# A change to a kernel

A Trainium2 kernel in raw Bass. Each change is traced through the code before it is run; then its result is given, and at the end why.

## The inputs

From the reference program:

~~~python
kernel_name = 'mk_macaron_d2_jaxref_r4_4fc705'
~~~

The reference program's inputs, by name, type and shape:

~~~text
L0_attn_x: float32 [4, 1024, 256]
L0_attn_Wqkv: float32 [768, 256]
L0_attn_bqkv: float32 [768]
L0_attn_Wpre: float32 [16, 16]
L0_attn_Wpost: float32 [16, 16]
L0_attn_Wout: float32 [256, 256]
L0_attn_bout: float32 [256]
L0_ffn_Wr: float32 [256, 8]
L0_ffn_br: float32 [8]
L0_ffn_W_up: float32 [4, 256, 682]
L0_ffn_b_up: float32 [4, 682]
L0_ffn_W_down: float32 [8, 682, 256]
L0_ffn_b_down: float32 [8, 256]
L1_attn_w_qkv: float32 [256, 768]
L1_attn_proj_matrix: float32 [16, 16, 64]
L1_attn_w_out: float32 [256, 256]
L1_attn_b_out: float32 [256]
L1_ffn_W_r: float32 [256, 256]
L1_ffn_W_k: float32 [256, 256]
L1_ffn_W_v: float32 [256, 256]
L1_ffn_mu_r: float32 [256]
L1_ffn_mu_k: float32 [256]
~~~

## The kernel

This version passes the check below. Parts that the changes do not touch are left out, as marked.

~~~python
import math
from contextlib import ExitStack, contextmanager
import concourse.bass as bass
from concourse import mybir
P = 128
ALU = mybir.AluOpType
ACT = mybir.ActivationFunctionType
F32 = mybir.dt.float32
BF16 = mybir.dt.bfloat16
I32 = mybir.dt.int32
AX_X = mybir.AxisListType.X
BATCH, SEQ, DIM = 4, 1024, 256
KC = DIM // P
TILES = BATCH * SEQ // P
CHUNK = 512
CT = CHUNK // P
# ... lines 17 to 30 left out
    def sem(n):
        taken.append(nc.alloc_semaphore(name=f"{name}_{n}"))
        return taken[-1]
# ... lines 34 to 37 left out
    def __init__(self, nc, g, sem, x_in=None):
# ... lines 39 to 72 left out
        sb = lambda n, s, d=F32: ctx.enter_context(nc.sbuf_tensor(n, s, d))
# ... lines 74 to 82 left out
        sem = ctx.enter_context(stage_semaphores(nc, "out"))
# ... lines 84 to 92 left out
def channel_mix(nc, g, name, w_r, w_k, w_v, mu_r, mu_k, x_in=None):
    with ExitStack() as ctx:
        sb = lambda n, s, d=F32: ctx.enter_context(nc.sbuf_tensor(f"{name}_{n}", s, d))
        ps = lambda n, s: ctx.enter_context(nc.psum_tensor(f"{name}_{n}", s, F32))
        sem = ctx.enter_context(stage_semaphores(nc, name))
# ... lines 98 to 104 left out
        gate = sb("gate", [P, CT, DIM])
# ... lines 106 to 108 left out
        psT = ps("psT", [P, KC, CHUNK])
# ... lines 110 to 144 left out
        def _(dve):
            def normalise(n):
                for t in range(CT):
                    tile = n * CT + t
                    last = nc.vector.tensor_scalar(
                        xn[:, t, :], g.x[:, bass.ds(tile, 1), :].rearrange("p a d -> p (a d)"),
                        g.aggr[:, bass.ds(tile, 1), 0], g.rstd[:, bass.ds(tile, 1)], ALU.subtract, ALU.mult)
# ... lines 152 to 159 left out
            def step(n, slot, left):
# ... lines 161 to 163 left out
                if left >= 2:
                    dve.wait_ge(transposed, n + 2)
                    normalise(n + 2)
                if left >= 1:
# ... lines 168 to 171 left out
                nc.vector.scalar_tensor_tensor(delta[:, slot], psV[:, :, :], 0.5, gate[:, :, :], ALU.mult, ALU.mult).then_inc(delta_ready, 1)
# ... lines 173 to 183 left out
        def _(pool):
            def difference(n, slot):
                pool.wait_ge(xT_ready, n + 2)
                pool.wait_ge(mixed_ready, n + 1)
                nc.gpsimd.tensor_tensor(diff[:, :, :], xT[:, slot, :, 1:CHUNK + 1], xT[:, slot, :, 0:CHUNK], ALU.subtract).then_inc(diff_ready, 1)
            def step(n, slot, left):
# ... lines 190 to 192 left out
                if left >= 1:
# ... lines 194 to 205 left out
        def _(act):
            def copy_transposed(n, slot):
                act.wait_ge(transposed, n + 1)
                act.wait_ge(mixed_ready, n + 1)
                if slot == 0:
                    nc.scalar.copy(xT[:, 1, :, 0:1], psT[:, :, CHUNK - 1:CHUNK])
                nc.scalar.copy(xT[:, slot, :, 1:CHUNK + 1], psT[:, :, :]).then_inc(xT_ready, 1)
            def step(n, slot, left):
                if left >= 1:
# ... lines 215 to 217 left out
                nc.scalar.activation(gate[:, :, :], psR[:, :, :], ACT.Sigmoid).then_inc(gate_ready, 1)
# ... lines 219 to 223 left out
        def _(pe):
            def transposes(n):
                pe.wait_ge(xn_ready, n + 1)
                pe.wait_ge(xT_ready, n + 1)
                for t in range(CT):
                    for c in range(KC):
                        last = nc.tensor.transpose(psT[:, c, t * P:(t + 1) * P], xn[:, t, c * P:(c + 1) * P], g.ident[:, :])
                last.then_inc(transposed, 1)
            def step(n, slot, left):
# ... lines 233 to 237 left out
                if left >= 1:
# ... lines 239 to 267 left out
def talking_heads(nc, g, x_dram, w_qkv, b_qkv, w_pre, w_post, w_post_all, w_out, b_out, cos, sin, same_token):
    with ExitStack() as ctx:
        sb = lambda n, s, d=F32: ctx.enter_context(nc.sbuf_tensor(f"at_{n}", s, d))
        ps = lambda n, s: ctx.enter_context(nc.psum_tensor(f"at_{n}", s, F32))
        sem = ctx.enter_context(stage_semaphores(nc, "at"))
# ... lines 273 to 320 left out
        psT = psO[:, :, :].rearrange("p c i -> p (c i)")
        const_in = sem("const_in")
# ... lines 323 to 368 left out
        def groups(eng, b, step):
            def quad(t, q, left=SLOTS, after_tile=False):
                for slot in range(SLOTS):
                    step(b, t, q * SLOTS + slot, slot, min(left + SLOTS - 1 - slot, SLOTS), after_tile)
# ... lines 373 to 383 left out
            quad(BT - 1, quads - 1, left=0)
        @block.sync
        def _(sp):
# ... lines 387 to 389 left out
            for dst, src in ((wqkv[:, :, :], w_qkv.rearrange("(c p) d -> p c d", p=P)),
# ... lines 391 to 396 left out
                sp.dma_start(dst, src).then_inc(const_in, 16)
            sp.wait_ge(wout_zero, 1)
            for q in range(4):
                own = slice(q * 32 + (q % 2) * HD, q * 32 + (q % 2) * HD + HD)
                sp.dma_start(wout[own], w_out[own]).then_inc(const_in, 16)
# ... lines 402 to 410 left out
        def _(dve):
# ... lines 412 to 415 left out
            def layer_norm(b):
# ... lines 417 to 426 left out
                for t in range(BT):
                    nc.vector.tensor_scalar(xn[:, t, :], x_next[:, t, :], aggr[:, t, 0:1], rstd[:, t:t + 1],
                                            ALU.subtract, ALU.mult).then_inc(xn_ready, 1)
# ... lines 430 to 432 left out
            dve.wait_ge(const_in, 16 * CONSTS)
# ... lines 434 to 445 left out
            nc.vector.scalar_tensor_tensor(wp_lo[:, :], flat_post, rescale[:, 0:1], wp_hi[:, :], ALU.mult, ALU.subtract).then_inc(const_ready, 1)
# ... lines 447 to 460 left out
            def low_p(n, slot):
                dve.wait_ge(p_hi_done, made(n))
                nc.vector.scalar_tensor_tensor(p_lo[:, slot, :], p_full[:, slot, :], rsum[:, slot:slot + 1],
                                               p_hi[:, slot, :], ALU.mult, ALU.subtract).then_inc(p_lo_done, 1)
            def step(b, t, k, slot, left, after_tile):
                n = b * GROUPS + t * TG + k
                ahead = (slot + 2) % SLOTS
                if left >= 2:
                    row_max(n + 2, ahead)
                if left >= 1:
                    low_p(n + 1, (slot + 1) % SLOTS)
                if left >= SLOTS:
                    high_q(b, t * TG + k + SLOTS, slot)
                if left >= 2:
                    row_sum(n + 2, ahead)
            with dve.Fori(0, BATCH) as b:
                def k_low(t):
                    m = b * BT + t
                    dve.wait_ge(qk_copied, m + 1)
                    cols = slice(t * P, (t + 1) * P)
                    nc.vector.tensor_tensor(k_lo[:, :, cols], psT[:, 256:512].rearrange("p (c i) -> p c i", c=KC),
                                            k_hi[:, :, cols].bitcast(F32), ALU.subtract).then_inc(qk_ready, 1)
                for t in range(BT):
# ... lines 484 to 498 left out
                    nc.vector.tensor_tensor(rot[:, :, 0, :], rot[:, :, 0, :], rope_a[:, :, 0, :], ALU.subtract).then_inc(rot_ready, 1)
# ... lines 500 to 522 left out
        def _(pool):
# ... lines 524 to 532 left out
            def build_q(b, k, slot):
# ... lines 534 to 539 left out
                nc.gpsimd.tensor_tensor(q_lo[:, slot], q_full[:, :, :, :].rearrange("p c g i -> p c (g i)"),
                                        q_hi[:, slot].bitcast(F32), ALU.subtract).then_inc(q_built, 1)
            def step(b, t, k, slot, left, after_tile):
                if left >= SLOTS - 1:
# ... lines 544 to 556 left out
        def _(act):
# ... lines 558 to 570 left out
            def copy_a(n, k, half):
                act.wait_ge(mixed_done, n * 2 + half + 1 + 2 * SLOTS)
                nc.scalar.copy(a[:, half * 4:half * 4 + 4, :, bass.ds(k * GI, GI)],
                               psM[:, half, :].rearrange("p (j g i) -> p j g i", j=4, g=HEADS)).then_inc(a_done, 1)
            def copy_o(b, t):
                act.wait_ge(o_done, b * BT + t + 1)
                nc.scalar.copy(oT[:, bass.ds(t, 1), :, :].rearrange("p a c i -> p (a c) i"), psO[:, :, :]).then_inc(oT_ready, 1)
            def step(b, t, k, slot, left, after_tile):
# ... lines 579 to 581 left out
                if left >= 2:
# ... lines 583 to 586 left out
            with act.Fori(0, BATCH) as b:
                def qk_copy(t):
                    m = b * BT + t
                    act.wait_ge(rot_transposed, m + 2)
                    cols = slice(t * P, (t + 1) * P)
                    nc.scalar.copy(qT[:, :, cols], psT[:, 0:256].rearrange("p (c i) -> p c i", c=KC))
                    kps = psT[:, 256:512].rearrange("p (c i) -> p c i", c=KC)
                    nc.scalar.copy(k_bf[:, :, cols], kps)
                    nc.scalar.copy(k_hi[:, :, cols], kps).then_inc(qk_copied, 1)
                def xn_copy(t):
                    m = b * BT + t
                    act.wait_ge(xn_transposed, m + 1)
                    nc.scalar.copy(xnT[:, t % 2], psM[:, t % 2, 0:DIM].rearrange("p (c i) -> p c i", c=KC)).then_inc(xnT_ready, 1)
# ... lines 600 to 612 left out
        def _(pe):
# ... lines 614 to 617 left out
            def logits(n, slot):
                pe.wait_ge(q_built, made(n))
                pe.wait_ge(exp_done, n - 1 + SLOTS)
                for half in range(2):
                    keys = slice(half * 512, half * 512 + 512)
                    k = 0
                    for c in range(KC):
                        for left, right in ((q_hi, k_hi), (q_hi, k_lo), (q_lo, k_bf)):
                            last = nc.tensor.matmul(psL[:, slot % 2, keys], left[:, slot, c, :], right[:, c, keys], start=k == 0, stop=k == 5)
                            k += 1
                last.then_inc(logits_done, 1)
            def mix(n, slot):
                pe.wait_ge(p_lo_done, made(n))
                for half in range(2):
                    pe.wait_ge(a_done, free2(n * 2 + half))
                    for j in range(4):
                        keys = slice(half * 512 + j * P, half * 512 + (j + 1) * P)
# ... lines 635 to 651 left out
            def step(b, t, k, slot, left, after_tile):
                n = b * GROUPS + t * TG + k
                if left >= 2:
# ... lines 655 to 658 left out
            with pe.Fori(0, BATCH) as b:
                def qk_transpose(t):
# ... lines 661 to 667 left out
                    for c in range(2 * KC):
                        last = nc.tensor.transpose(psT[:, c * P:(c + 1) * P], flat[:, c * P:(c + 1) * P], g.ident[:, :])
# ... lines 670 to 714 left out
def linear_attention(nc, g, name, w_qkv, proj, w_out, b_out):
    with ExitStack() as ctx:
        sb = lambda n, s, d=F32: ctx.enter_context(nc.sbuf_tensor(f"{name}_{n}", s, d))
        ps = lambda n, s: ctx.enter_context(nc.psum_tensor(f"{name}_{n}", s, F32))
        sem = ctx.enter_context(stage_semaphores(nc, name))
# ... lines 720 to 741 left out
        psT = ps("psT", [P, KC, CHUNK])
        psQ = ps("psQ", [P, 2, CHUNK])
        psF = ps("psF", [P, FS, CHUNK])
        const_in = sem("const_in")
# ... lines 746 to 781 left out
        def _(sp):
            sp.dma_start(wqkv[:, :, :], w_qkv.rearrange("(c p) d -> p c d", p=P)).then_inc(const_in, 16)
            sp.dma_start(wout[:, :, :], w_out.rearrange("(c p) d -> p c d", p=P)).then_inc(const_in, 16)
            sp.dma_start(bout[:, :], b_out.partition_broadcast(P)).then_inc(const_in, 16)
# ... lines 786 to 795 left out
        def _(dve):
            def layer_norm(b):
                for k in range(BT):
                    t = b * BT + k
                    last = nc.vector.tensor_scalar(
                        xn[:, k, :], g.x[:, bass.ds(t, 1), :].rearrange("p a d -> p (a d)"),
                        g.aggr[:, bass.ds(t, 1), 0], g.rstd[:, bass.ds(t, 1)], ALU.subtract, ALU.mult)
# ... lines 803 to 844 left out
            dve.wait_ge(const_in, 16 * 3)
# ... lines 846 to 869 left out
        def _(act):
# ... lines 871 to 875 left out
            def copy_kvT(b, half):
                act.wait_ge(kvT_done, b * 2 + (half + 1))
                nc.scalar.copy(kvT[0:QUAD * V1, 2 * half:2 * half + 2, :], psQ[0:QUAD * V1, half, :].rearrange("p (g f) -> p g f", g=2)).then_inc(kvT_ready, 1)
                act.wait_ge(kvT_ready, b * 2 + (half + 1))
                act.sem_inc(slot_free[half], 1)
            def copy_qkv(b, h):
                act.wait_ge(transposed, b * HB + (h + 1))
                nc.scalar.copy(xT[:, :, :], psT[:, :, :]).then_inc(xT_ready, 1)
                act.wait_ge(xT_ready, b * HB + (h + 1))
                act.sem_inc(psT_free, 1)
                for k in range(6):
# ... lines 887 to 895 left out
                    nc.scalar.copy(into, source).then_inc(qkv_ready, 1)
                    act.wait_ge(qkv_ready, b * QKV_UNITS + (u + 1))
                    act.sem_inc(slot_free[u % 2], 1)
            def copy_kv(b):
                act.wait_ge(kv_transposed, b + 1)
                for m in range(2):
                    rows, cols = slice(m * FEAT, (m + 1) * FEAT), slice(m * HD, (m + 1) * HD)
                    for k in range(2):
                        lo = (2 * k + m) * V1
                        source = psT[rows, :, 0:4 * QUAD * V1].rearrange("p a (j v) -> p a j v", v=QUAD * V1)[:, :, k::2, :]
                        pick = lambda a: a[rows, :, cols].rearrange("p (a j) v -> p a j v", a=2)[:, :, k::2, :]
                        nc.scalar.copy(pick(kv), source[:, :, :, lo:lo + HD]).then_inc(kv_ready, 1)
                        nc.scalar.copy(pick(k_sum), source[:, :, :, lo + HD:lo + V1].broadcast_to([FEAT, 2, 2, HD])).then_inc(kv_ready, 1)
# ... lines 909 to 936 left out
        def _(pe):
# ... lines 938 to 948 left out
            def qkv(b, h, used):
# ... lines 950 to 952 left out
                for t in range(CT):
                    for c in range(KC):
                        last = nc.tensor.transpose(psT[:, c, t * P:(t + 1) * P], xn[:, h * CT + t, c * P:(c + 1) * P], g.ident[:, :])
# ... lines 956 to 969 left out
            def body(b, more):
# ... lines 971 to 985 left out
                for pair in range(PAIRS):
                    group, k = divmod(pair, 2)
                    lo = (pair % 4) * QUAD * V1
                    last = nc.tensor.transpose(psT[:, pair // 4, lo:lo + QUAD * V1], kvT[0:QUAD * V1, group, k * P:(k + 1) * P], g.ident[0:QUAD * V1, 0:QUAD * V1])
                last.then_inc(kv_transposed, 1)
                pe.wait_ge(kv_ready, b * 8 + 8)
                for o in range(O_UNITS):
                    h, c = divmod(o, KC)
                    pe.wait_ge(psF_free, b * F_USES + (UNITS + 2 * o + 2 if o else UNITS + FS))
                    for part, left in ((1, k_sum), (0, kv)):
                        for q in range(4):
                            last = nc.tensor.matmul(psF[q * 32:(q + 1) * 32, (UNITS + 2 * o + part) % FS, :], left[:, c * 4 + q, :],
# ... lines 998 to 1009 left out
            pe.wait_ge(const_in, 16 * 3)
# ... lines 1011 to 1014 left out
EXPERTS = 8
PER_GROUP = 2
FFN = int(DIM * 4 * (2.0 / 3.0))
FB = (FFN + P - 1) // P
FLAST = FFN - (FB - 1) * P
CAPACITY = TILES * P // EXPERTS
EC = CAPACITY // P
ROW = DIM + EXPERTS
BLOCKED = 4096.0
def route(nc, g, name, w_r, b_r, rows_dram, tri, seg, tok_p, tok_t, x_in, copies):
    with ExitStack() as ctx:
        sb = lambda n, s, d=F32: ctx.enter_context(nc.sbuf_tensor(f"{name}_{n}", s, d))
        ps = lambda n, s: ctx.enter_context(nc.psum_tensor(f"{name}_{n}", s, F32))
        sem = ctx.enter_context(stage_semaphores(nc, name))
# ... lines 1029 to 1051 left out
        before = sb("before", [P, 2, EXPERTS, TILES])
# ... lines 1053 to 1055 left out
        psT = ps("psT", [P, 2, 4, KC, P])
# ... lines 1057 to 1059 left out
        const_in = sem("const_in")
# ... lines 1061 to 1084 left out
        def _(sp):
            norm.load(sp)
            for dst, src in ((wr[:, :, :], w_r.rearrange("(c p) e -> p c e", p=P)), (br[:, :], b_r.partition_broadcast(P)),
# ... lines 1088 to 1090 left out
                sp.dma_start(dst, src).then_inc(const_in, 16)
# ... lines 1092 to 1100 left out
        def _(dve):
            norm.statistics(dve)
            dve.wait_ge(const_in, 16 * 6)
            nc.vector.tensor_copy(tri_bf[:, :], tri_sb[:, :]).then_inc(const_ready, 1)
            nc.vector.memset(ones_bf[:, :], 1.0).then_inc(const_ready, 1)
            with dve.Fori(0, TILES // 4) as i:
                for k in range(4):
                    t = i * 4 + k
                    last = nc.vector.tensor_scalar(
                        g.rows[:, bass.ds(t, 1), 0:DIM].rearrange("p a d -> p (a d)"),
                        g.x[:, bass.ds(t, 1), :].rearrange("p a d -> p (a d)"),
                        g.aggr[:, bass.ds(t, 1), 0], g.rstd[:, bass.ds(t, 1)], ALU.subtract, ALU.mult)
# ... lines 1113 to 1117 left out
            nc.vector.tensor_tensor(logit[:, :, :], logit[:, :, :], top[:, :].unsqueeze(2).broadcast_to([P, TILES, EXPERTS]), ALU.subtract).then_inc(shifted, 1)
# ... lines 1119 to 1128 left out
            def keep():
                link(nc.vector.scalar_tensor_tensor(kept[:, :], psC[:, 0:EXPERTS], float(CAPACITY), cand[:, :], ALU.is_ge, ALU.mult))
                link(nc.vector.tensor_tensor(thr[:, :], thr[:, :], kept[:, :], ALU.max))
            with nc.allow_low_precision(reason="counts of at most 32 are exact in bfloat16"):
# ... lines 1133 to 1147 left out
                link(nc.vector.scalar_tensor_tensor(thr[:, :], psC[:, 0:EXPERTS], float(CAPACITY), cand[:, :], ALU.is_ge, ALU.mult))
# ... lines 1149 to 1153 left out
            dve.wait_ge(prefix_done, 1)
            link(nc.vector.tensor_copy(flat(total[:, :, :, :]), psC[:, :]))
            dve.sem_inc(total_ready, 1)
            link(nc.vector.tensor_tensor_scan(flat(running[:, :, :, :]), segment[:, :], flat(total[:, :, :, :]), 0.0, ALU.mult, ALU.add))
            link(nc.vector.tensor_tensor(flat(before[:, :, :, :]), flat(running[:, :, :, :]), flat(total[:, :, :, :]), ALU.subtract))
            dve.wait_ge(prefix_done, 2)
            link(nc.vector.tensor_tensor(flat(before[:, :, :, :]), flat(before[:, :, :, :]), psC[:, :], ALU.add))
            link(nc.vector.tensor_tensor(before[:, 1], before[:, 1], running[:, 0, :, TILES - 1:TILES].broadcast_to([P, EXPERTS, TILES]), ALU.add))
            link(nc.vector.tensor_tensor(before[:, :, :, :], before[:, :, :, :], mask[:, :, :, :], ALU.mult))
            link(nc.vector.tensor_tensor(pos[:, :, :], before[:, 0], before[:, 1], ALU.add))
            link(nc.vector.tensor_tensor(hi[:, :, :], mask[:, 0], mask[:, 1], ALU.add))
            link(nc.vector.tensor_scalar(hi[:, :, :], hi[:, :, :], -BLOCKED, BLOCKED, ALU.mult, ALU.add))
            link(nc.vector.tensor_tensor(pos[:, :, :], pos[:, :, :], hi[:, :, :], ALU.add))
            link(nc.vector.tensor_scalar(hi[:, :, :], pos[:, :, :], float(P), None, ALU.is_ge))
            for k in range(2, EC):
                link(nc.vector.scalar_tensor_tensor(hi[:, :, :], pos[:, :, :], float(k * P), hi[:, :, :], ALU.is_ge, ALU.add))
            link(nc.vector.scalar_tensor_tensor(low[:, :, :], hi[:, :, :], -float(P), pos[:, :, :], ALU.mult, ALU.add))
            for k in range(EC):
                nc.vector.tensor_scalar(values[:, :, :, k, 0], hi[:, :, :], float(k), tokp[:, 0:1], ALU.is_equal, ALU.mult)
                nc.vector.scalar_tensor_tensor(values[:, :, :, k, 1], hi[:, :, :], float(k), tokt[:, :, :], ALU.is_equal, ALU.mult)
        @block.gpsimd
        def _(pool):
            norm.roots(pool)
        @block.scalar
        def _(act):
            def copy_tokens(n):
                act.wait_ge(transposed, n + 1)
                nc.scalar.copy(xT[:, n % 2], psT[:, n % 2]).then_inc(xT_ready, 1)
            copy_tokens(0)
            for n in range(TILES // 4):
                if n + 1 < TILES // 4:
                    copy_tokens(n + 1)
                act.wait_ge(by_expert_done, n + 1)
                if n >= 2:
                    act.wait_ge(routed, n - 1)
                nc.scalar.copy(by_expert[:, n % 2], psE[0:EXPERTS, n % 2]).then_inc(by_expert_ready, 1)
            act.wait_ge(shifted, 1)
            nc.scalar.activation(logit[:, :, :], logit[:, :, :], ACT.Exp).then_inc(exp_ready, 1)
        @block.tensor
        def _(pe):
            def transposes(n, slot):
                pe.wait_ge(xn_ready, n + 1)
                for k in range(4):
                    for c in range(KC):
                        last = nc.tensor.transpose(psT[:, slot, k, c, :], g.rows[:, n * 4 + k, c * P:(c + 1) * P], g.ident[:, :])
                last.then_inc(transposed, 1)
            def to_tokens(n):
                pe.wait_ge(by_expert_ready, n + 1)
                for k in range(4):
                    last = nc.tensor.transpose(psR[:, n * 4 + k, :], by_expert[:, n % 2, k, :], g.ident[0:EXPERTS, 0:EXPERTS])
                last.then_inc(routed, 1)
            pe.wait_ge(const_ready, 2)
            pe.wait_ge(copies_done, 1)
            transposes(0, 0)
            for n in range(TILES // 4):
                slot = n % 2
                if n + 1 < TILES // 4:
                    if n >= 1:
                        pe.wait_ge(xT_ready, n)
                    transposes(n + 1, 1 - slot)
                pe.wait_ge(xT_ready, n + 1)
                if n >= 2:
                    pe.wait_ge(by_expert_ready, n - 1)
                for c in range(KC):
                    last = nc.tensor.matmul(psE[0:EXPERTS, slot], wr[:, c, :], xT[:, slot, :, c, :], start=c == 0, stop=c == KC - 1)
                last.then_inc(by_expert_done, 1)
                if n >= 1:
                    to_tokens(n - 1)
            to_tokens(TILES // 4 - 1)
            for k in range(len(EXP_STEPS) + MANTISSA + 1):
                pe.wait_ge(counted, k + 1)
                nc.tensor.matmul(psC[:, 0:EXPERTS], ones_bf[:, :], count[:, :], start=True, stop=True).then_inc(summed, 1)
            pe.wait_ge(masks_ready, 2)
            flat = mask[:, :, :, :].rearrange("p m e t -> p (m e t)")
            nc.tensor.matmul(psC[:, :], ones_bf[:, :], flat, start=True, stop=True).then_inc(prefix_done, 1)
            pe.wait_ge(total_ready, 1)
            nc.tensor.matmul(psC[:, :], tri_bf[:, :], flat, start=True, stop=True).then_inc(prefix_done, 1)
def experts(nc, g, name, x_dram, rows_dram, w_up, b_up, w_down, b_down, iota128):
    with ExitStack() as ctx:
        sb = lambda n, s, d=F32: ctx.enter_context(nc.sbuf_tensor(f"{name}_{n}", s, d))
# ... lines 1234 to 1245 stand in the diff
        number = sb("number", [P, EXPERTS, EC, 2])
        index = sb("index", [P, EXPERTS, EC], I32)
        psI = ps("psI", [P, 2, 512])
        psT = ps("psT", [P, KC, CAPACITY])
        psU = ps("psU", [P, 2, CAPACITY])
        psD = ps("psD", [P, EC, DIM])
        const_in = sem("const_in")
        gathered = [sem(f"gathered{e}") for e in range(EXPERTS)]
        iota_in = sem("iota_in")
        onehot_ready = sem("onehot_ready")
        listed = sem("listed")
        number_ready = sem("number_ready")
        index_ready = sem("index_ready")
# ... lines 1259 to 1265 stand in the diff
        y_bias = sem("y_bias")
        y_ready = sem("y_ready")
        added = sem("added")
        block = ctx.enter_context(nc.Block())
        GROUPS_ = EXPERTS // PER_GROUP
        size = lambda f: P if f < FB - 1 else FLAST
        @block.sync
        def _(sp):
            full = (FB - 1) * P
            sp.dma_start(iota_row[:, :], iota128.partition_broadcast(P)).then_inc(iota_in, 16)
            sp.dma_start(bup[:, 0:FB - 1, :], b_up[0:full, :].rearrange("(f p) g -> p f g", p=P)).then_inc(const_in, 16)
            sp.dma_start(bup[0:FLAST, FB - 1, :], b_up[full:FFN, :]).then_inc(const_in, 16)
# ... lines 1278 to 1289 stand in the diff
        def _(pool):
            for e in range(EXPERTS):
                pool.wait_ge(index_ready, e + 1)
                for k in range(EC):
                    c = e * EC + k
                    nc.gpsimd.indirect_dma_start(
                        rows[:, c, :], None, rows_dram, bass.IndirectOffsetOnAxis(ap=index[:, e, k:k + 1], axis=0)).then_inc(gathered[e], 16)
            for e in range(EXPERTS):
                pool.wait_ge(y_ready, e + 1)
                if e:
                    pool.wait_ge(added, e * EC * 16)
                for k in range(EC):
                    c = e * EC + k
                    nc.gpsimd.indirect_dma_start(
                        x_dram, bass.IndirectOffsetOnAxis(ap=index[:, e, k:k + 1], axis=0), y[:, e % 2, k, :], None,
                        compute_op=ALU.add).then_inc(added, 16)
            pool.wait_ge(added, EXPERTS * EC * 16)
        @block.vector
        def _(dve):
            dve.wait_ge(iota_in, 16)
            def make_index(e):
                dve.wait_ge(listed, e + 1)
                nc.vector.tensor_copy(number[:, e], psI[:, e % 2, 0:EC * 2].rearrange("p (k v) -> p k v", v=2)).then_inc(number_ready, 1)
                dve.wait_ge(number_ready, e + 1)
                nc.vector.scalar_tensor_tensor(index[:, e, :], number[:, e, :, 1], float(P), number[:, e, :, 0],
                                               ALU.mult, ALU.add).then_inc(index_ready, 1)
            for e in range(EXPERTS):
                if e >= 2:
                    dve.wait_ge(listed, e - 1)
                nc.vector.tensor_tensor(onehot[:, e % 2], g.place[:, e, :].unsqueeze(2).broadcast_to([P, TILES, P]),
                                        iota_row[:, :].unsqueeze(1).broadcast_to([P, TILES, P]), ALU.is_equal).then_inc(onehot_ready, 1)
                if e == 0:
                    make_index(0)
                elif e >= 2:
# ... lines 1324 to 1330 stand in the diff
                    dve.wait_ge(added, (e - 1) * EC * 16)
                nc.vector.tensor_tensor(y[:, slot], psD[:, :, :], bdown[:, e, :].unsqueeze(1).broadcast_to([P, EC, DIM]), ALU.add).then_inc(y_bias, 1)
                dve.wait_ge(y_bias, e + 1)
                for k in range(EC):
# ... lines 1335 to 1353 stand in the diff
                pe.wait_ge(onehot_ready, e + 1)
                if e >= 2:
                    pe.wait_ge(number_ready, e - 1)
                for t in range(TILES):
                    last = nc.tensor.matmul(psI[:, e % 2, 0:EC * 2], onehot[:, e % 2, t, :],
                                            g.values[:, e, t].rearrange("p k v -> p (k v)"), start=t == 0, stop=t == TILES - 1)
                last.then_inc(listed, 1)
            def take(e):
                pe.wait_ge(gathered[e], EC * 16)
                if e:
                    pe.wait_ge(rowsT_ready, e)
                for k in range(EC):
                    for c in range(KC):
# ... lines 1367 to 1390 stand in the diff
            take(0)
            make_list(2)
            up(0)
            make_list(3)
            make_list(4)
            take(1)
            for e in range(EXPERTS):
                if e + 1 < EXPERTS:
                    up(e + 1)
                if e == 0:
                    for later in range(5, EXPERTS):
                        make_list(later)
                if e + 2 < EXPERTS:
                    take(e + 2)
                down(e)
def moe(nc, g, name, a, x_dram, x_from, rows_dram, copies=()):
    with ExitStack() as ctx:
        g.place = ctx.enter_context(nc.sbuf_tensor(f"{name}_place", [P, EXPERTS, TILES], F32))
        g.values = ctx.enter_context(nc.sbuf_tensor(f"{name}_values", [P, EXPERTS, TILES, EC, 2], BF16))
        with residual(nc, g, name), nc.sbuf_tensor(f"{name}_gather_rows", [P, TILES, ROW], F32) as g.rows:
            route(nc, g, f"{name}_r", a["Wr"], a["br"], rows_dram, a["tri"], a["seg"], a["tok_p"], a["tok_t"], x_from, copies)
        experts(nc, g, f"{name}_x", x_dram, rows_dram, a["W_up"], a["b_up"], a["W_down"], a["b_down"], a["iota"])
def program(nc, a, out):
    with ExitStack() as ctx:
        g = Common()
        g.ident = ctx.enter_context(nc.sbuf_tensor("ident", [P, P], F32))
        x_dram = nc.dram_tensor("x_scratch", [TILES * P, DIM], F32).ap()
        rows_dram = nc.dram_tensor("rows_scratch", [TILES * P, ROW], F32).ap()
        moe(nc, g, "moe1", a, x_dram, a["x"], rows_dram, ((g.ident[:, :], a["ident"]), (x_dram, a["x"])))
        talking_heads(nc, g, x_dram, a["Wqkv"], a["bqkv"], a["Wpre"], a["Wpost"], a["Wpost_all"], a["Wout"], a["bout"], a["cos"], a["sin"], a["same_token"])
        moe(nc, g, "moe2", a, x_dram, x_dram, rows_dram)
        with residual(nc, g, "last"):
            channel_mix(nc, g, "mix1", a["W_r"], a["W_k"], a["W_v"], a["mu_r"], a["mu_k"], x_dram)
            linear_attention(nc, g, "lin", a["w_qkv"], a["proj_matrix"], a["w_out"], a["b_out"])
            channel_mix(nc, g, "mix2", a["W_r"], a["W_k"], a["W_v"], a["mu_r"], a["mu_k"])
            store(nc, g, out)
def kernel(**inputs):
    import numpy as _np
    import concourse.bacc as _bacc
    from concourse import mybir as _mybir
    from concourse.bass_utils import run_bass_kernel_spmd as _run
    f32 = _np.float32
    w = {name: _np.asarray(value) for name, value in inputs.items()}
    inv = (1.0 / f32(10000.0) ** (_np.arange(0, HD, 2, dtype=f32) / f32(HD))).astype(f32)
    angle = (_np.arange(SEQ, dtype=f32)[:, None] * inv[None, :]).astype(f32).astype(_np.float64)
    arrays = {
        "x": w["L0_attn_x"].reshape(BATCH * SEQ, DIM),
        "Wqkv": w["L0_attn_Wqkv"].T,
        "bqkv": w["L0_attn_bqkv"],
        "Wpre": _np.repeat(w["L0_attn_Wpre"].T, HD, axis=0),
        "Wpost": _np.repeat(w["L0_attn_Wpost"].T, GI, axis=0),
        "Wpost_all": w["L0_attn_Wpost"].reshape(-1),
        "Wout": _np.repeat(w["L0_attn_Wout"].T.reshape(OC, HEADS // OC, 1, HD, DIM), 2, axis=2).reshape(OC, P, DIM).transpose(1, 0, 2),
        "bout": w["L0_attn_bout"],
        "cos": _np.cos(angle).astype(f32),
        "sin": _np.sin(angle).astype(f32),
        "same_token": _np.tile(_np.eye(GI, dtype=f32), (HEADS, HEADS)),
        "ident": _np.eye(P, dtype=f32),
        "Wr": w["L0_ffn_Wr"],
        "br": w["L0_ffn_br"],
        "W_up": w["L0_ffn_W_up"],
        "b_up": w["L0_ffn_b_up"].T,
        "W_down": w["L0_ffn_W_down"],
        "b_down": w["L0_ffn_b_down"].reshape(-1),
        "iota": _np.arange(P, dtype=f32),
        "tri": _np.triu(_np.ones((P, P), f32), 1),
        "seg": _np.tile((_np.arange(TILES) > 0).astype(f32), 2 * EXPERTS),
        "tok_p": _np.arange(P, dtype=f32)[:, None],
        "tok_t": _np.tile(_np.arange(TILES, dtype=f32), EXPERTS),
        "w_qkv": w["L1_attn_w_qkv"],
        "proj_matrix": w["L1_attn_proj_matrix"],
        "w_out": w["L1_attn_w_out"],
        "b_out": w["L1_attn_b_out"],
        "W_r": w["L1_ffn_W_r"].T,
        "W_k": w["L1_ffn_W_k"].T,
        "W_v": w["L1_ffn_W_v"].T,
        "mu_r": w["L1_ffn_mu_r"].reshape(KC, P).T,
        "mu_k": w["L1_ffn_mu_k"].reshape(KC, P).T,
    }
    nc = _bacc.Bacc("TRN2", target_bir_lowering=False, num_devices=1)
    feed, args = {}, {}
    for name, array in arrays.items():
        array = _np.ascontiguousarray(array)
        feed[f"in_{name}"] = array
        args[name] = nc.dram_tensor(f"in_{name}", array.shape, _mybir.dt.from_np(array.dtype), kind="ExternalInput").ap()
    out = nc.dram_tensor("out", (BATCH * SEQ, DIM), F32, kind="ExternalOutput").ap()
    program(nc, args, out)
    r = _run(nc, [feed], core_ids=[0])
    return r.results[0]["out"].reshape(BATCH, SEQ, DIM)
~~~

## The check

Each version is built for the chip and then run in the instruction-level simulator with its race detector on. The run must end, and the outputs must be finite and agree with the reference within bounds. A version can fail by a data race, a semaphore race, a deadlock, NaN or inf, wrong values, a read of memory that it has not written, or a refusal by the build. The simulator fills memory that was never written with NaN and refuses most reads of bytes that still belong to an earlier tile.

## Change 1, to the kernel above

~~~diff
--- before.py
+++ after.py
@@ -1234,12 +1234,19 @@
         ps = lambda n, s: ctx.enter_context(nc.psum_tensor(f"{name}_{n}", s, F32))
         sem = ctx.enter_context(stage_semaphores(nc, name))
         rows = sb("rows", [P, EXPERTS * EC, ROW])
-        rowsT = sb("rowsT", [P, KC, CAPACITY])
+        rowsT_hi = sb("rowsT_hi", [P, KC, CAPACITY], F32R)
+        rowsT_lo = sb("rowsT_lo", [P, KC, CAPACITY], F32R)
         wup = sb("wup", [P, KC, FFN])
         bup = sb("bup", [P, FB, EXPERTS // PER_GROUP])
+        wup_hi = sb("wup_hi", [P, KC, FFN], F32R)
+        wup_lo = sb("wup_lo", [P, KC, FFN], F32R)
         wdown = sb("wdown", [P, PER_GROUP, FB, DIM])
+        wdown_hi = sb("wdown_hi", [P, FB, DIM], F32R)
+        wdown_lo = sb("wdown_lo", [P, FB, DIM], F32R)
         bdown = sb("bdown", [P, EXPERTS, DIM])
-        hidden = sb("hidden", [P, 2, FB, CAPACITY])
+        hidden = sb("hidden", [P, 2, CAPACITY])
+        hidden_hi = sb("hidden_hi", [P, 2, FB, CAPACITY], F32R)
+        hidden_lo = sb("hidden_lo", [P, 2, FB, CAPACITY], F32R)
         y = sb("y", [P, 2, EC, DIM])
         iota_row = sb("iota_row", [P, P])
         onehot = sb("onehot", [P, 2, TILES, P], BF16)
@@ -1259,7 +1266,14 @@
         up_in = sem("up_in")
         down_in = [sem(f"down_in{m}") for m in range(PER_GROUP)]
         transposed = sem("transposed")
+        rowsT_high = sem("rowsT_high")
         rowsT_ready = sem("rowsT_ready")
+        up_high = sem("up_high")
+        up_ready = sem("up_ready")
+        down_high = sem("down_high")
+        down_ready = sem("down_ready")
+        hidden_high = sem("hidden_high")
+        hidden_split = sem("hidden_split")
         up_done = sem("up_done")
         hidden_ready = sem("hidden_ready")
         down_done = sem("down_done")
@@ -1278,12 +1292,12 @@
             sp.dma_start(bdown[:, :, :].rearrange("p e d -> p (e d)"), b_down.partition_broadcast(P)).then_inc(const_in, 16)
             for gr in range(GROUPS_):
                 if gr:
-                    sp.wait_ge(up_done, gr * PER_GROUP * FB)
+                    sp.wait_ge(up_ready, gr)
                 sp.dma_start(wup[:, :, :], w_up[gr].rearrange("(c p) f -> p c f", p=P)).then_inc(up_in, 16)
                 for m in range(PER_GROUP):
                     e = gr * PER_GROUP + m
                     if gr:
-                        sp.wait_ge(down_done, e - PER_GROUP + 1)
+                        sp.wait_ge(down_ready, e - PER_GROUP + 1)
                     sp.dma_start(wdown[:, m, 0:FB - 1, :], w_down[e, 0:full, :].rearrange("(f p) d -> p f d", p=P)).then_inc(down_in[m], 16)
                     sp.dma_start(wdown[0:FLAST, m, FB - 1, :], w_down[e, full:FFN, :]).then_inc(down_in[m], 16)
         @block.gpsimd
@@ -1324,7 +1338,30 @@
                     make_index(e - 1)
             make_index(EXPERTS - 1)
             dve.wait_ge(const_in, 48)
-            for e in range(EXPERTS):
+            def low_rows(e):
+                dve.wait_ge(rowsT_high, e + 1)
+                nc.vector.tensor_tensor(rowsT_lo[:, :, :], psT[:, :, :], rowsT_hi[:, :, :].bitcast(F32), ALU.subtract).then_inc(rowsT_ready, 1)
+            def low_up(gr):
+                dve.wait_ge(up_high, gr + 1)
+                nc.vector.tensor_tensor(wup_lo[:, :, :], wup[:, :, :], wup_hi[:, :, :].bitcast(F32), ALU.subtract).then_inc(up_ready, 1)
+            def low_down(e):
+                m = e % PER_GROUP
+                dve.wait_ge(down_high, e + 1)
+                nc.vector.tensor_tensor(wdown_lo[:, 0:FB - 1, :], wdown[:, m, 0:FB - 1, :], wdown_hi[:, 0:FB - 1, :].bitcast(F32), ALU.subtract)
+                nc.vector.tensor_tensor(wdown_lo[0:FLAST, FB - 1, :], wdown[0:FLAST, m, FB - 1, :],
+                                        wdown_hi[0:FLAST, FB - 1, :].bitcast(F32), ALU.subtract).then_inc(down_ready, 1)
+            def split_hidden(e):
+                for f in range(FB):
+                    n = e * FB + f
+                    dve.wait_ge(hidden_ready, n + 1)
+                    if e >= 2 and f == 0:
+                        dve.wait_ge(down_done, e - 1)
+                    part = slice(0, size(f))
+                    nc.vector.tensor_copy(hidden_hi[part, e % 2, f, :], hidden[part, n % 2, :]).then_inc(hidden_high, 1)
+                    dve.wait_ge(hidden_high, n + 1)
+                    nc.vector.tensor_tensor(hidden_lo[part, e % 2, f, :], hidden[part, n % 2, :],
+                                            hidden_hi[part, e % 2, f, :].bitcast(F32), ALU.subtract).then_inc(hidden_split, 1)
+            def finish(e):
                 slot = e % 2
                 dve.wait_ge(down_done, e + 1)
                 if e >= 2:
@@ -1335,19 +1372,63 @@
                     c = e * EC + k
                     last = nc.vector.tensor_scalar(y[:, slot, k, :], y[:, slot, k, :], rows[:, c, DIM + e:DIM + e + 1], 0.5, ALU.mult, ALU.mult)
                 last.then_inc(y_ready, 1)
+            low_up(0)
+            low_rows(0)
+            split_hidden(0)
+            low_down(0)
+            low_rows(1)
+            for e in range(EXPERTS):
+                if e + 1 < EXPERTS:
+                    split_hidden(e + 1)
+                if e + 2 < EXPERTS:
+                    if e % PER_GROUP == 0:
+                        low_up(e // PER_GROUP + 1)
+                    low_rows(e + 2)
+                finish(e)
+                if e + 1 < EXPERTS:
+                    low_down(e + 1)
         @block.scalar
         def _(act):
-            act.wait_ge(const_in, 48)
-            for e in range(EXPERTS):
+            def high_rows(e):
                 act.wait_ge(transposed, e + 1)
-                nc.scalar.copy(rowsT[:, :, :], psT[:, :, :]).then_inc(rowsT_ready, 1)
+                if e:
+                    act.wait_ge(up_done, e * FB)
+                nc.scalar.copy(rowsT_hi[:, :, :], psT[:, :, :]).then_inc(rowsT_high, 1)
+            def high_up(gr):
+                act.wait_ge(up_in, (gr + 1) * 16)
+                if gr:
+                    act.wait_ge(up_done, gr * PER_GROUP * FB)
+                nc.scalar.copy(wup_hi[:, :, :], wup[:, :, :]).then_inc(up_high, 1)
+            def high_down(e):
+                m = e % PER_GROUP
+                act.wait_ge(down_in[m], (e // PER_GROUP + 1) * 32)
+                if e:
+                    act.wait_ge(down_done, e)
+                nc.scalar.copy(wdown_hi[:, 0:FB - 1, :], wdown[:, m, 0:FB - 1, :])
+                nc.scalar.copy(wdown_hi[0:FLAST, FB - 1, :], wdown[0:FLAST, m, FB - 1, :]).then_inc(down_high, 1)
+            def gate(e):
                 for f in range(FB):
                     n = e * FB + f
                     act.wait_ge(up_done, n + 1)
-                    if e >= 2 and f == 0:
-                        act.wait_ge(down_done, e - 1)
-                    nc.scalar.activation(hidden[0:size(f), e % 2, f, :], psU[0:size(f), n % 2, :], ACT.Silu,
+                    if n >= 2:
+                        act.wait_ge(hidden_split, n - 1)
+                    nc.scalar.activation(hidden[0:size(f), n % 2, :], psU[0:size(f), n % 2, :], ACT.Silu,
                                          bias=bup[0:size(f), f, e // PER_GROUP:e // PER_GROUP + 1]).then_inc(hidden_ready, 1)
+            act.wait_ge(const_in, 48)
+            high_up(0)
+            high_rows(0)
+            gate(0)
+            high_down(0)
+            high_rows(1)
+            for e in range(EXPERTS):
+                if e + 1 < EXPERTS:
+                    gate(e + 1)
+                if e + 2 < EXPERTS:
+                    if e % PER_GROUP == 0:
+                        high_up(e // PER_GROUP + 1)
+                    high_rows(e + 2)
+                if e + 1 < EXPERTS:
+                    high_down(e + 1)
         @block.tensor
         def _(pe):
             def make_list(e):
@@ -1367,24 +1448,31 @@
                         last = nc.tensor.transpose(psT[:, c, k * P:(k + 1) * P], rows[:, e * EC + k, c * P:(c + 1) * P], g.ident[:, :])
                 last.then_inc(transposed, 1)
             def up(e):
-                pe.wait_ge(up_in, (e // PER_GROUP + 1) * 16)
+                pe.wait_ge(up_ready, e // PER_GROUP + 1)
                 pe.wait_ge(rowsT_ready, e + 1)
                 for f in range(FB):
                     n = e * FB + f
                     if n >= 2:
                         pe.wait_ge(hidden_ready, n - 1)
+                    k = 0
                     for c in range(KC):
-                        last = nc.tensor.matmul(psU[0:size(f), n % 2, :], wup[:, c, f * P:f * P + size(f)], rowsT[:, c, :], start=c == 0, stop=c == KC - 1)
+                        for left, right in ((wup_hi, rowsT_hi), (wup_lo, rowsT_hi), (wup_hi, rowsT_lo)):
+                            last = nc.tensor.matmul(psU[0:size(f), n % 2, :], left[:, c, f * P:f * P + size(f)], right[:, c, :], start=k == 0, stop=k == 3 * KC - 1)
+                            k += 1
                     last.then_inc(up_done, 1)
             def down(e):
-                pe.wait_ge(down_in[e % PER_GROUP], (e // PER_GROUP + 1) * 32)
-                pe.wait_ge(hidden_ready, (e + 1) * FB)
+                pe.wait_ge(down_ready, e + 1)
+                pe.wait_ge(hidden_split, (e + 1) * FB)
                 if e:
                     pe.wait_ge(y_ready, e)
                 for k in range(EC):
+                    i = 0
                     for f in range(FB):
-                        last = nc.tensor.matmul(psD[:, k, :], hidden[0:size(f), e % 2, f, k * P:(k + 1) * P], wdown[0:size(f), e % PER_GROUP, f, :],
-                                                start=f == 0, stop=f == FB - 1)
+                        part = slice(0, size(f))
+                        for left, right in ((hidden_hi, wdown_hi), (hidden_hi, wdown_lo), (hidden_lo, wdown_hi)):
+                            last = nc.tensor.matmul(psD[:, k, :], left[part, e % 2, f, k * P:(k + 1) * P], right[part, f, :],
+                                                    start=i == 0, stop=i == 3 * FB - 1)
+                            i += 1
                 last.then_inc(down_done, 1)
             make_list(0)
             make_list(1)
~~~

### Trace

1. Hunks, in order.
 - Buffers of `experts`: `rowsT` becomes `rowsT_hi`/`rowsT_lo`. `wup_hi/lo`, `wdown_hi/lo` and `hidden_hi/lo` are added in F32R. `hidden` shrinks to `[P, 2, CAPACITY]`.
 - Semaphores: `rowsT_high`, `up_high`, `up_ready`, `down_high`, `down_ready`, `hidden_high`, `hidden_split`.
 - Sync queue: reloads of `wup` and `wdown` wait on `up_ready` and `down_ready` instead of `up_done` and `down_done`.
 - Vector: new `low_rows`, `low_up`, `low_down`, `split_hidden`. The finishing loop becomes `finish(e)`. All of it is placed after the index phase.
 - Scalar: `high_rows`, `high_up`, `high_down`, `gate`, in a new order.
 - Tensor: `up` waits `up_ready` and issues three products per chunk. `down` waits `down_ready` and `hidden_split` and issues three products per block. The calling order of `make_list`, `take`, `up` and `down` is not changed.

2. Space. CAPACITY = 4096/8 = 512, EC = 4, FFN = 682, FB = 6, FLAST = 42. Bytes per partition: rows 32·264·4 = 33792; rowsT pair 8192; wup with its pair 3·5456 = 16368; bup 96; wdown 12288 with pair 12288; bdown 8192; hidden 4096; its pair 2·24576 = 49152; y 8192; iota 512; onehot 16384; number and index 384. That is 169936. `place`, `values` and `ident` add 1024 + 4096 + 512, giving 175568. The Trainium skill's SBUF page gives about 208 KiB usable, 212992 bytes. Over 36 KiB remain, apart from whatever `Common` keeps in unprinted lines.

3. Operands. `F32R` is not among the printed constants, but lines 17 to 30 are left out; its definition cannot be judged here. `.bitcast(F32)` on a high part already appears in `k_hi[:, :, cols].bitcast(F32)`. Each subtraction has at most one PSUM input: `low_rows` reads psT plus an SBUF tensor. Partial blocks use `0:42` on both matmul operands, and the unwritten rows 42..127 of block 5 are not read by `low_down`, `split_hidden` or `down`.

4. Is psT safe when two engines read it? `high_rows` reads it and increments `rowsT_high`; `low_rows` waits `rowsT_high >= e + 1` before its own read and then increments `rowsT_ready`. PE's `take(e)` waits `rowsT_ready >= e`. Both readers are therefore done before psT is rewritten, and they do not overlap on the bank.

5. Are the single copies of the split weights reused too early? `high_up(gr)` waits `up_done >= gr*12`, so both experts of the previous group have finished their matmuls. `low_up` follows through `up_high`, and `up` through `up_ready`. `high_down(e)` waits `down_done >= e`. `high_rows(e)` waits `up_done >= e*6`. These writes come after their last readers.

6. Sync reload of `wup` for gr = 1: `up_ready >= 1` means `low_up(0)` read `wup`, and that read comes after `high_up(0)` through `up_high`. The raw `wup` has no PE reader now, so the lost `up_done` wait takes nothing needed with it. The same reasoning covers `wdown` with `down_ready`: for e = 2 the wait is 1, which is `low_down(0)` on slot m = 0.

7. `hidden`, two slots by n: `gate` at n = 2 waits `hidden_split >= 1`, which is the split of n = 0. `split_hidden` at e = 2 waits `down_done >= 1` before it overwrites slot 0 of the pair. In order on those lines.

8. Startup, engine by engine. The question is whether Vector can reach `low_up(0)` before Tensor needs it. Tensor's order as printed: `make_list(0)`, `make_list(1)`, `take(0)`, `make_list(2)`, `up(0)`, `make_list(3)`, `make_list(4)`, `take(1)`, and lists 5 to 7 inside trip e = 0 after `up(1)`.
 Vector's order: the index loop over e = 0..7, then `make_index(EXPERTS - 1)`, `dve.wait_ge(const_in, 48)`, then `low_up(0)`, `low_rows(0)`.

9. Run Vector's index loop by hand.
 - e = 0: onehot 0, then `make_index(0)` waits `listed >= 1`, met by `make_list(0)`. `index_ready` becomes 1 and the gather of expert 0 can run.
 - e = 1: onehot 1, with no index step since neither `e == 0` nor `elif e >= 2` holds.
 - e = 2: wait `listed >= 1`, onehot 2, `make_index(1)` waits `listed >= 2`, met by `make_list(1)`.
 - e = 3: wait `listed >= 2`, onehot 3, `make_index(2)` waits `listed >= 3`.
 - e = 4: wait `listed >= 3`, onehot 4, `make_index(3)` waits `listed >= 4`.

10. Run Tensor against it. Lists 0 and 1 run on onehots 0 and 1. `take(0)` needs `gathered[0] >= 64`, supplied after `index_ready` = 1. `make_list(2)` needs `onehot_ready >= 3` and `number_ready >= 1`, both supplied, so `listed` = 3. Next is `up(0)`: `pe.wait_ge(up_ready, e // PER_GROUP + 1)` asks for `up_ready >= 1`.

11. Who increments `up_ready`? Only `low_up`, on Vector, whose first call follows the whole index phase. Vector stands at `make_index(3)`, on `dve.wait_ge(listed, 4)`. The fourth increment of `listed` comes from `make_list(3)`, which Tensor's program puts after `up(0)`. Tensor waits on Vector and Vector waits on Tensor.

12. Can another engine break the cycle? Scalar completes `high_up(0)` and `high_rows(0)`, then `gate(0)` waits `up_done >= 1`, which `up(0)` must give. Sync waits `up_ready >= 1` for group 1. GpSimd waits `index_ready >= 4`. None of them increments `listed` or `up_ready`. Even with `up_ready` granted, `rowsT_ready >= 1` also comes only from `low_rows(0)`, after the same index phase.

13. Before the change, `rowsT_ready` came from Scalar's copy and `up` waited on the load semaphore `up_in`. `up(0)` therefore needed nothing from Vector past the index phase, which explains why the unchanged Tensor order used to run.

14. The cycle does not depend on timing: both waits sit in fixed program order, in the first call of `experts` for moe1. The weights, PSUM and slot checks show no race ahead of it. The only thing that could come earlier is a build refusal over an F32R detail in unprinted lines, and nothing printed indicates one. The forecast is a deadlock, with Tensor at `up(0)` and Vector at `make_index(3)`.

Verdict before the run: it deadlocks (chance of passing: 2 in 100).

### Result

The version deadlocked.

~~~text
DeadlockException: Deadlock detected!
simulate(): machine quiescent with 19 timeline(s) still parked — deadlock:
  core 0 I-1194: parked on SemWait { wait: SyncWait { sync_type: semaphore, id: 111, ant_name: Some("moe1_x_listed"), wait_mode: sem_ge_imm, wait_value: Some(4), wait_reg: None }, receive_overhead_ns: 7 }
  core 0 I-1536: parked on SemWait { wait: SyncWait { sync_type: semaphore, id: 126, ant_name: Some("moe1_x_up_done"), wait_mode: sem_ge_imm, wait_value: Some(1), wait_reg: None }, receive_overhead_ns: 8 }
[cut]
~~~

## Trying a fix

Step 11 found this fault. The wait for `moe1_x_listed` at 4 is Vector's in `make_index(3)`; that for `moe1_x_up_done` at 1 is Scalar's in `gate(0)`. Tensor's wait is in the cut part. Tensor must issue every `make_list` before `up(0)`, including lists 5 to 7.

~~~diff
--- before.py
+++ after.py
@@ -1478,15 +1478,11 @@
             make_list(1)
             take(0)
-            make_list(2)
+            for later in range(2, EXPERTS):
+                make_list(later)
             up(0)
-            make_list(3)
-            make_list(4)
             take(1)
             for e in range(EXPERTS):
                 if e + 1 < EXPERTS:
                     up(e + 1)
-                if e == 0:
-                    for later in range(5, EXPERTS):
-                        make_list(later)
                 if e + 2 < EXPERTS:
                     take(e + 2)
~~~

List 7 needs `onehot_ready` at 8 and `number_ready` at 6, which Vector supplies without `up`. `listed` then reaches 8 and Vector proceeds to `low_up(0)` and `low_rows(0)`. Followed by hand, the later trips of all queues close, and Sync's reloads arrive before `high_up` and `high_down` need them. No buffer or semaphore is added. The remaining risk is a race or a value fault in the split products that the deadlock hid. Chance of passing: 88 in 100.

The patched version passed the check.

The run confirms that the cycle is gone and that the split products stay within the check; the patched version was not run on a chip. The patch cures the fault. It gives up the order in which lists 3 to 7 followed `up(0)`, and lists 5 to 7 `up(1)`. "Tensor must issue every `make_list` before `up(0)`" holds only while Vector keeps its order. Vector's order is another place to mend, but moving `low_up(0)` and `low_rows(0)` ahead of `make_index(3)` is not enough. `up(0)` at n = 4 waits for `hidden_ready` at 3, and `gate(0)` at n = 2 first waits for `hidden_split` at 1, so `split_hidden(0)` must move ahead of `make_index(3)` too. With lists 5 to 7 left after `up(1)`, `low_rows(1)` and `split_hidden(1)` must likewise come ahead of `make_index(5)`. That order was not run.

## Why change 1 failed

The rule comes from the code: an engine runs its program in order, and here each of two engines holds the increment the other awaits behind its own wait. Before the change `up(0)` waited on Sync's load and on Scalar's copy and activations. Of Vector's `make_index` calls these needed only `make_index(0)`, whose index the gather for `take(0)` uses.

A chip would hang as well (not run): each engine follows its own instruction stream, and the Trainium skill's page on debugging hangs lists unsatisfiable semaphore waits as a cause.

The trace in hindsight. Steps 9 to 12 decided it, and they hold: the hand run placed Vector, Tensor and Scalar before the simulator did. Recounted, FB = 6, `listed` = 3 at the stall, and the space sum of 175568 bytes hold too.

Step 3 rested on left-out lines for `F32R`; a program that was built and simulated settles that doubt. The patched version keeps the weight, psT and `hidden` lines of steps 4 to 7 unchanged, and the simulator raised nothing against them. The trace named no second fault, and the run showed none.

To carry over. When a change makes an engine's wait depend on work that another engine does after waits of its own, run the programs side by side from the start. Check that none of those earlier waits needs, directly or through a third engine, an increment that the first engine issues only after its wait.
